# A change to a kernel

A Trainium2 kernel in raw Bass. Each change is traced through the code before it is run; then its result is given, and at the end why.

## The inputs

From the reference program:

~~~python
kernel_name = 'mk_early_fusion_embed_d1_tok_img768_r4_3b362c'
~~~

The reference program's inputs, by name, type and shape:

~~~text
x: float32 [8, 3, 128, 128]
x_txt: int32 [8, 128]
itok_BS_0_4999: int32 [8, 128]
mask_BS_i0_1: int32 [8, 128]
pos_BS: int32 [8, 128]
L0_tok_patch_w: float32 [192, 3, 16, 16]
L0_tok_patch_b: float32 [192]
L0_tok_ln_g: float32 [192]
L0_tok_ln_b: float32 [192]
L0_tok_qkv_w: float32 [192, 576]
L0_tok_qkv_b: float32 [576]
L0_tok_proj_w: float32 [192, 192]
L0_tok_proj_b: float32 [192]
L0_tok_ff1_w: float32 [192, 768]
L0_tok_ff1_b: float32 [768]
L0_tok_ff2_w: float32 [768, 192]
L0_tok_ff2_b: float32 [192]
L0_txt_word_table: float32 [30522, 192]
L0_txt_domain_table: float32 [1250, 128]
L0_txt_pos_table: float32 [128, 192]
L0_txt_type_table: float32 [2, 192]
L0_txt_proj_w: float32 [192, 128]
L0_txt_proj_b: float32 [192]
L0_txt_ln_gamma: float32 [192]
L0_txt_ln_beta: float32 [192]
L0_attn_ln1_g: float32 [192]
L0_attn_ln1_b: float32 [192]
L0_attn_attn_qkv_w: float32 [192, 576]
L0_attn_attn_qkv_b: float32 [576]
L0_attn_attn_proj_w: float32 [192, 192]
L0_attn_attn_proj_b: float32 [192]
L0_attn_ssm_qkv_w: float32 [192, 576]
L0_attn_ssm_qkv_b: float32 [576]
L0_attn_ssm_out_w: float32 [192, 192]
L0_attn_ssm_out_b: float32 [192]
L0_attn_ssm_ln_g: float32 [192]
L0_attn_ssm_ln_b: float32 [192]
L0_attn_out_w: float32 [192, 192]
L0_attn_out_b: float32 [192]
L0_attn_mlp_w1: float32 [192, 768]
L0_attn_mlp_b1: float32 [768]
L0_attn_mlp_w2: float32 [768, 192]
L0_attn_mlp_b2: float32 [192]
L0_attn_lnm_g: float32 [192]
L0_attn_lnm_b: float32 [192]
L0_ffn_gate_w: float32 [16, 192]
L0_ffn_shared_wg: float32 [2, 192, 768]
L0_ffn_shared_wu: float32 [2, 192, 768]
L0_ffn_shared_wd: float32 [2, 768, 192]
L0_ffn_wg: float32 [16, 192, 768]
L0_ffn_wu: float32 [16, 192, 768]
L0_ffn_wd: float32 [16, 768, 192]
~~~

## The kernel

This version passes the check below. Parts that the changes do not touch are left out, as marked.

~~~python
import numpy as np
import concourse.bass as bass
from concourse import mybir
from contextlib import ExitStack
F32 = mybir.dt.float32
I32 = mybir.dt.int32
U32 = mybir.dt.uint32
ALU = mybir.AluOpType
ACT = mybir.ActivationFunctionType
AX = mybir.AxisListType
B = 8
IMG = 64
TXT = 128
L = IMG + TXT
D = 192
DM = 128
DR = D - DM
REST = (slice(DR, DM), slice(0, DR))
FF = 768
FM = FF // 128
NH, DH = 12, 16
HG = NH // 4
NI = B * IMG
IT = NI // 128
PAIRS = B // 2
PT = 2 * L
TP = PT // 128
NT = PAIRS * TP
NTOK = B * L
# ... lines 30 to 32 left out
RF = TOPK * NTOK // 128
# ... lines 34 to 36 left out
FR = RF // RR
# ... lines 38 to 46 left out
GROUPS = PAIRS * HG
HP = NH // 2
TURNED_HEADS = [4 * (k % HG) + k // HG for k in list(range(0, NH, 2)) + list(range(1, NH, 2))]
WARM = 18
VB0 = 4 * HP * DH
VA, V2A, VT, V2T, VI = range(5)
VB = 5
UP_BANKS = (5, 6, 7, 5, 6, 7)
DOWN_BANKS = (7, 5, 6)
CHUNKS = ((0, 0), (1, 0), (0, 1), (1, 1), (0, 2), (1, 2))
EARLY = 4
COLS = {}
_c = 0
for _name, _n in [("tok_ln_g", 2), ("tok_ln_b", 2), ("tok_ff1_b", FM), ("tok_ff2_b", 2), ("tok_q_b", HG),
                  ("tok_k_b", HG), ("tok_v_b", 2), ("tok_proj_b", 2), ("ln1_g", 2), ("ln1_b", 2), ("q_b", 3), ("k_b", 3),
                  ("attn_proj_b", 2), ("ssm_ln_g", 2), ("ssm_ln_b", 2),
                  ("lnm_g", 2), ("lnm_b", 2), ("mlp_b1", FM), ("iota", 1), ("kind", 1)]:
    COLS[_name] = _c
    _c += _n
NCOL = _c
ROWS = {}
_c = 0
# ... lines 69 to 72 left out
def build(nc, a, out):
    ctx = ExitStack()
    with ctx:
# ... lines 76 to 79 left out
        ident = sb("ident", [128, 128])
        ones = sb("ones", [1, 512])
        cols = sb("cols", [128, NCOL])
# ... lines 83 to 109 left out
        minus_half = sb("minus_half", [128, 4])
# ... lines 111 to 114 left out
        h_sb = sb("h_sb", [128, IT + B, D])
        acc = sb("acc", [128, NT, D])
        X = sb("X", [128, 2, NTOK])
        chosen = sb("chosen", [128, TOPK, NT, E_R])
        weight = sb("weight", [128, TOPK, NT])
        earlier = sb("earlier", [128, 128])
# ... lines 121 to 124 left out
        st_in = sb("st_in", [128, IT + B, 6])
        mv_in = sb("mv_in", [128, IT + B, 2])
        ve_in = sb("ve_in", [128, IT + B])
        rs_in = sb("rs_in", [128, IT + B])
# ... lines 129 to 131 left out
        PS = ctx.enter_context(nc.psum_tensor("PS", [128, 8, 512], F32))
# ... lines 133 to 143 left out
        names = """patch_mm a_ve a_rs a_z a_zT a_x a_ff1 a_h a_ff2 a_y a_mm a_q a_k a_vmm a_v a_pb a_s a_sub a_exp
            a_pT a_ptc a_o a_on a_oT a_at a_pj a_x1 a_hmm h_img
            t_hot t_dT t_dc t_pm t_rd t_ve t_rs t_z t_g h_txt
            p_ve1 p_rs1 p_x p_ve2 p_rs2 p_z p_zT p_xn
# ... lines 148 to 155 left out
        S = {n: sem(n) for n in names}
        scr = ExitStack()
        def tb(name, shape, dt=F32):
            return scr.enter_context(nc.sbuf_tensor(name, shape, dt))
# ... lines 160 to 165 left out
        y1T = tb("y1T", [128, 2, NI])
        words = tb("words", [128, B, D])
        aTA = tb("aTA", [128, 2, NI])
        ptA = tb("ptA", [128, HP, 128])
        w_patch = tb("w_patch", [128, FM, D])
        patches = tb("patches", [128, FM, NI])
        place = tb("place", [128, B * TXT], I32)
        place_hot = tb("place_hot", [128, B, TXT])
        kind = tb("kind", [2, B * TXT], I32)
        kind_hot = tb("kind_hot", [2, B, TXT])
        dom = tb("dom", [128, B, 128])
        w_txt = tb("w_txt", [128, D])
        w_pos = tb("w_pos", [128, D])
        w_kind = tb("w_kind", [2, D])
        b_kind = tb("b_kind", [2, D])
        domT = tb("domT", [128, B, 128])
        w_tqk = tb("w_tqk", [128, HG, 3, 128])
        w_tv = tb("w_tv", [128, 2, D])
        pe_tab = tb("pe_tab", [128, 2, IMG])
        gam_txt = tb("gam_txt", [128, D])
        bet_txt = tb("bet_txt", [128, D])
        tq = tb("tq", [128, HG, NI])
        tk = tb("tk", [128, HG, NI])
        pA = tb("pA", [128, 2, NH, IMG])
        zA = tb("zA", [128, IT, D])
        oA = tb("oA", [128, IT, D])
        tv = tb("tv", [128, B, HP, DH + 1])
        mxA = tb("mxA", [128, NH])
        rcA = tb("rcA", [128, NH])
        pb2 = tb("pb2", [128, 2])
        ids = tb("ids", [128, 2, B], I32)
        mvT = tb("mvT", [128, B, 2])
        veT = tb("veT", [128, B])
        rsT = tb("rsT", [128, B])
        stT = tb("stT", [128, 6])
# ... lines 201 to 210 left out
        va = tb2("va", [128, 2 * 2 * VB * NH, HS])
# ... lines 212 to 233 left out
        before = tb3("before", [128, NT, E_R])
# ... lines 235 to 268 left out
        def col(name, i=0, n=128):
            return cols[0:n, COLS[name] + i:COLS[name] + i + 1]
        def row(name, n=D):
            return rows[0:1, ROWS[name]:ROWS[name] + n]
        def values_at(p, s, kind, lo=0, hi=128, n=DH, count=1):
            at = (((p % 2) * 2 + s) * VB + kind) * NH
            return va[lo:hi, at:at + count * NH, 0:n]
        def first_rows(p, kind, at):
            o = (p % 2) * 2 * VB * NH
            v = va[at:at + 1, o:o + 2 * VB * NH, 0:DH].rearrange("p (s k) e -> p s k e", s=2)
            return v[:, :, kind * NH:kind * NH + NH, :]
        def project_place(p, k):
            return k if p == 0 or k == 2 else 1 - k
        def normal_at(t):
            p, k = divmod(t, TP)
            return p if k == 0 else IT + 2 * p + k - 1
        def head_rows(g, r, linear):
            first = (32 * (r // 2) if not linear else 64 + 32 * (r // 2)) if g == 2 else 64 * g + 32 * (r // 2)
            return slice(first, first + 32), 2 if g == 2 else (1 if linear else 0)
# ... lines 288 to 307 left out
        def slots_of(r, k):
            first = [r * FR + k] if k < FR else [r * 2 + RF, r * 2 + (RF + 1)]
            return [slice(i, i + 1) if isinstance(i, int) else bass.ds(i, 1) for i in first]
# ... lines 311 to 321 left out
        def _(sp):
            for dst, name in ((w_patch, "w_patch"), (patches, "patches")):
                sp.dma_start(dst[:, :, :], a[name]).then_inc(ld_patch, 16)
            for dst, name in ((ident, "ident"), (cols, "cols"), (rows, "rows")):
                sp.dma_start(dst[:, :], a[name]).then_inc(ld_const, 16)
            sp.dma_start(place[:, :], a["place"].broadcast_to([128, B * TXT])).then_inc(ld_txt, 16)
            sp.dma_start(kind[:, :], a["kind"].broadcast_to([2, B * TXT])).then_inc(ld_txt, 16)
# ... lines 329 to 332 left out
            for dst, name in ((pe_tab, "pe_tab"), (w_tff2, "w_tff2"), (w_tv, "w_tv"), (w_tproj, "w_tproj")):
# ... lines 334 to 349 left out
            sp.dma_start(x_slots.rearrange("(i p) d -> p i d", p=128),
                         zeros[:, :].rearrange("p (o d) -> p o d", o=1).broadcast_to([128, RT, D])).then_inc(S["zeroed"], 16)
# ... lines 352 to 371 left out
            for i in range(NT):
                sp.wait_ge(S["o_done"], i + 1)
                p, t = divmod(i, TP)
                if t == 0:
                    for k in range(2):
                        sp.dma_start(out[2 * p + k, 0:IMG, :], acc[IMG * k:IMG * k + IMG, i, :]).then_inc(stored, 16)
                else:
                    sp.dma_start(out[2 * p + t - 1, IMG:L, :], acc[:, i, :]).then_inc(stored, 16)
            sp.wait_ge(stored, 16 * 2 * B)
        @block.gpsimd
        def _(pool):
            pool.dma_start(ids[:, :, :], a["ids"]).then_inc(ld_idx, 16)
            pool.memset(ones[:, :], 1.0).then_inc(set_up, 1)
            pool.memset(minus_half[:, :], -0.5).then_inc(set_up, 1)
# ... lines 386 to 389 left out
            def fetch(dst, table, j):
                for b in range(B):
# ... lines 392 to 396 left out
            for i in range(IT):
                pool.wait_ge(S["a_ve"], i + 1)
                pool.tensor_tensor(rs[:, i:i + 1], ve[:, i:i + 1], minus_half[:, 0:1], ALU.pow).then_inc(S["a_rs"], 1)
            fetch(words, "word_table", 1)
            def text_gain(b):
                pool.wait_ge(S["t_z"], b + 1)
                pool.tensor_tensor(words[:, b, :], words[:, b, :], gam_txt[:, :], ALU.mult).then_inc(S["t_g"], 1)
# ... lines 404 to 415 stand in the diff
            pool.memset(sm[:, :, :], NEG).then_inc(set_up, 1)
            pool.memset(pb[:, :, :, SQ:PT], 0.0)
# ... lines 418 to 434 stand in the diff
                pool.tensor_tensor(rs[:, 0:TP], ve[:, 0:TP], minus_half[:, 0:TP], ALU.pow).then_inc(S[r], 1)
            def phi(p, k):
                at = 4 * p + k + 1
                chunk = 1 + k // 2
                half = slice(0, 128) if k < 2 else slice(DR, 128)
                n = half.stop - half.start
                e = ee[half, k % 2, :]
# ... lines 442 to 445 left out
                pool.tensor_tensor(carrier_p[half, :], minus_half[half, 0:1], minus_half[half, 1:2], ALU.add)
# ... lines 447 to 449 left out
                if k % 2:
                    pool.tensor_tensor(km[half, chunk, :], km[half, chunk, :], e, ALU.add).then_inc(S["phi"], 1)
                else:
                    pool.tensor_tensor(rt[half, :], rt[half, :], e, ALU.add).then_inc(S["phi_s"], 1)
                    pool.wait_ge(S["phi_s"], 2 * p + k // 2 + 1)
                    for odd in range(2):
                        ins = pool.tensor_tensor(qm[half, odd, chunk, :], rt[half, :],
                                                 parity[half, 2 + odd:3 + odd].broadcast_to([n, PT]), ALU.mult)
# ... lines 458 to 465 left out
            for q in range(PAIRS + 1):
# ... lines 467 to 479 left out
                if q == 0:
                    pool.wait_ge(S["p_z"], B + IT)
                    pool.tensor_tensor(h_sb[:, :, :], h_sb[:, :, :],
                                       b_m2[:, :].rearrange("p (o d) -> p o d", o=1).broadcast_to([128, NT, D]), ALU.add
                                       ).then_inc(S["pool_step"], 1)
                    pool.wait_ge(S["fold_v"], 1)
                    pool.tensor_tensor(acc[:, :, :], acc[:, :, :],
                                       const[:, :].rearrange("p (o d) -> p o d", o=1).broadcast_to([128, NT, D]), ALU.add
                                       ).then_inc(S["pool_step"], 1)
                    pool.wait_ge(S["pool_step"], 1)
                else:
# ... lines 491 to 493 left out
                    pool.tensor_tensor(hx[:, 1:TP, :], h_sb[:, IT + 2 * p:IT + 2 * p + 2, :], res[:, 1:TP, :], ALU.add
# ... lines 495 to 525 left out
        def _(act):
            act.wait_ge(ld_const, 48)
            act.wait_ge(set_up, 2)
            act.activation(carrier_a[:, 13:14], minus_half[:, 0:1], ACT.Gelu_apprx_tanh)
            for k in range(2):
                act.wait_ge(S["t_dT"], k + 1)
                act.activation(domT[:, 4 * k:4 * k + 4, :], PS[:, 6 + k, :].rearrange("p (b t) -> p b t", b=4), ACT.Copy).then_inc(S["t_dc"], 1)
            def gelu_tanh(base):
                for m in range(FM):
                    bank = m % 4 if base == 0 else 2 + m % 4
                    act.wait_ge(S["a_ff1"], base + m + 1)
                    act.activation(h1T[:, m, :], PS[:, bank, :], ACT.Gelu_apprx_tanh, bias=col("tok_ff1_b", m)
                                   ).then_inc(S["a_h"], 1)
            gelu_tanh(0)
            act.wait_ge(S["a_ff2"], 2)
            act.activation(y1T[:, 1, :], PS[:, 5, :], ACT.Identity, bias=col("tok_ff2_b", 1)).then_inc(S["a_y"], 1)
            for g in range(HG):
# ... lines 543 to 567 stand in the diff
                for c in range(2):
                    seqs = X[:, c, :].rearrange("p (b s) -> p b s", s=L)
                    ins = act.activation(seqs[:, 4 * n:4 * n + 4, IMG:L], PS[:, c, :].rearrange("p (b s) -> p b s", b=4),
                                         ACT.Identity, bias=col("ln1_b", c), scale=col("ln1_g", c))
                ins.then_inc(S["p_xn"], 1)
            def images_out(i, n, banks):
                act.wait_ge(S["p_zT"], 2 + min(i, 1) + 1)
                for c in range(2):
                    seqs = X[:, c, :].rearrange("p (b s) -> p b s", s=L)
                    ins = act.activation(seqs[:, 2 * i:2 * i + 2 * n, 0:IMG], PS[:, banks[c], 0:128 * n].rearrange("p (b s) -> p b s", s=IMG),
# ... lines 578 to 587 left out
            def keys_out(chunk, bank, rows):
                act.activation(km[rows, chunk, :], PS[rows, bank, 0:PT], ACT.Identity, bias=cols[rows, COLS["k_b"] + chunk:COLS["k_b"] + chunk + 1]
                               ).then_inc(S["k_out"], 1)
            def exponents(p, k, bank, rows):
                c = COLS["q_b" if k % 2 == 0 else "k_b"] + 1 + k // 2
# ... lines 593 to 596 left out
                act.activation(ee[rows, k % 2, :], PS[rows, bank, 0:PT], ACT.Exp, bias=cols[rows, c:c + 1]).then_inc(S["phi_e"], 1)
            def project_out(p, k, banks):
# ... lines 599 to 603 left out
                elif k == 1:
                    exponents(p, 0, a, slice(0, 128))
                    exponents(p, 1, b, slice(0, 128))
                else:
                    keys_out(2, b, slice(0, DR))
                    even_queries(p, 2, a, slice(0, DR))
                    exponents(p, 2, a, slice(DR, 128))
                    exponents(p, 3, b, slice(DR, 128))
            def weights_out(u, hh):
# ... lines 613 to 615 left out
                act.activation(pts[:, hh, :], PS[:, 2, 0:PT], ACT.Copy).then_inc(S["pT_out"], 1)
            def weights(u, hh):
# ... lines 618 to 620 left out
                for t, at in enumerate((slice(0, 128), slice(128, 256), slice(256, SQ + 1))):
                    e = act.activation(pb[:, u % 2, hh, at], sm[:, hh, at], ACT.Exp, bias=nm[:, hh, t:t + 1])
                e.then_inc(S["exp_out"], 1)
            def group_out(G, y):
# ... lines 625 to 627 left out
                act.activation(o_raw[:, y, :], PS[:, 3 + y, 0:PT], ACT.Copy).then_inc(S[("o_soft", "o_lin")[y]], 1)
            def attention_out(p):
# ... lines 630 to 633 left out
                act.activation(aoX[:, 1, :], flat[:, 0:2 * PT], ACT.Copy).then_inc(S["aT_out"], 1)
                act.activation(aoX[:, 0, 0:PT], flat[:, 2 * PT:3 * PT], ACT.Copy).then_inc(S["aT_out"], 1)
                act.activation(mix[DR:128, :], flat[DR:128, 3 * PT:4 * PT], ACT.Copy).then_inc(S["aT_out"], 1)
            def linear_turned(p):
                act.wait_ge(S["z1_mm"], p + 1)
                act.activation(zX[:, 1, :], PS[:, 7, 0:PT], ACT.Copy).then_inc(S["z1_out"], 1)
                act.activation(mix[0:DR, :], PS[0:DR, 6, 0:PT], ACT.Copy).then_inc(S["z1_out"], 1)
# ... lines 641 to 651 left out
            def inputs_turned(p):
                act.wait_ge(S["c_x3T"], p + 1)
                act.activation(X[:, :, PT * p:PT * p + PT], PS[:, 6:8, 0:PT], ACT.Copy).then_inc(S["c_x3s"], 1)
            def step(q, j):
# ... lines 656 to 659 left out
                if j == 4 and q >= 1:
                    act.activation(carrier_a[:, 2 * p + 1:2 * p + 2], minus_half[:, 0:1], ACT.Exp)
                if j == 1 and q == 0:
                    act.wait_ge(S["fold_mm"], 2)
                    act.activation(w_po[:, 0, :], PS[:, 5, 0:D], ACT.Copy).then_inc(S["fold_a"], 1)
                    act.activation(w_po[DR:128, 2, :], PS[DR:128, 6, 0:D], ACT.Copy).then_inc(S["fold_a"], 1)
                elif j == 1:
                    attention_out(p)
                elif j == 2 and q >= 1:
# ... lines 669 to 672 left out
                if j == 0 and q < PAIRS:
                    act.wait_ge(S["su_mm"], q + 1)
                    act.activation(first_rows(q, VI, CH), PS[CH:CH + 1, 7, 0:2 * D].rearrange("p (s h e) -> p s h e", s=2, e=DH), ACT.Copy
                                   ).then_inc(S["vi_row"], 1)
                elif j == 4 and q + 1 < PAIRS:
# ... lines 678 to 708 left out
            def silu_loop(first, rounds):
                with act.Fori(0, rounds) as r:
                    for k in range(2):
                        act.wait_ge(S["e_up"], r * 2 + (first + k + 1))
                        act.wait_ge(S["e_gu"], r * 2 + (first + k - 1))
                        act.activation(sg[:, (first + k) % 2, :], PS[:, (first + k) % 2, :], ACT.Silu).then_inc(S["e_sg"], 1)
            def table_of(function, place):
                act.activation(carrier_a[:, place:place + 1], minus_half[:, 0:1], function)
# ... lines 717 to 734 left out
            table_of(ACT.Exp, 11)
            act.wait_ge(S["c_ls"], 1)
            act.activation(lg[:, :, :], lg[:, :, :], ACT.Exp).then_inc(S["c_ex"], 1)
# ... lines 738 to 741 left out
            def tokens_out(i, j):
                act.wait_ge(S["r_xT"], i + 1)
                act.activation(xt[:, j, :, :], PS[:, 6 + j, 0:2 * 128].rearrange("p (c t) -> p c t", c=2), ACT.Copy
                               ).then_inc(S["r_xe"], 1)
            def results_out(i, n, j):
# ... lines 747 to 749 left out
                act.activation(ys[:, j, :], PS[:, 4 + j, 0:D], ACT.Copy).then_inc(S["r_ye"], 1)
# ... lines 751 to 772 left out
        def _(dve):
# ... lines 774 to 776 left out
            def link(ins, alone=False):
                links[0] += 1
                ins.then_inc(vs, 1)
                dve.wait_ge(vs, links[1] + links[0])
                if alone:
                    carry()
# ... lines 783 to 787 left out
            dve.tensor_scalar(phi_b[:, :], cols[:, COLS["q_b"]:COLS["q_b"] + 6], 1e-4, None, ALU.add)
            for i in range(IT):
                dve.wait_ge(S["patch_mm"], i + 1)
                statistics(PS[:, i, 0:D], i, 1e-5, st[:, 0, :], mv, ve).then_inc(S["a_ve"], 1)
            for i in range(IT):
# ... lines 793 to 803 left out
            dve.wait_ge(S["a_zT"], IT)
            for c in range(2):
                dve.scalar_tensor_tensor(xT[:, c, :].rearrange("p (b s) -> p b s", s=IMG),
                                         PS[:, 4 + c, :].rearrange("p (b s) -> p b s", s=IMG), col("tok_ln_g", c),
                                         pe_tab[:, c:c + 1, :].broadcast_to([128, B, IMG]), ALU.mult, ALU.add).then_inc(S["a_x"], 1)
            def text_sum(b):
# ... lines 810 to 812 left out
                dve.tensor_tensor(words[:, b, :], PS[:, 6 + b // 2 % 2, D * (b % 2):D * (b % 2) + D], words[:, b, :], ALU.add
                                  ).then_inc(S["t_rd"], 1)
                dve.wait_ge(S["t_rd"], b + 1)
# ... lines 816 to 818 left out
                dve.tensor_scalar(words[:, b, :], words[:, b, :], mvT[:, b, 0:1], rsT[:, b:b + 1], ALU.subtract, ALU.mult
                                  ).then_inc(S["t_z"], 1)
            def text_sums(*seqs):
                for b in seqs:
                    text_sum(b)
            def text_norms(*seqs):
                for b in seqs:
                    text_norm(b)
# ... lines 827 to 848 stand in the diff
            def z_in(t):
                return zA[:, t, :] if t < IT else words[:, t - IT, :]
            def norm_statistics(src, tiles, done):
                for t in tiles:
                    ins = dve.bn_stats(st_in[:, t, :], src(t))
                link(ins, True)
                for t in tiles:
                    ins = dve.bn_aggr(mv_in[:, t, :], st_in[:, t, :])
                link(ins)
                at = slice(tiles[0], tiles[-1] + 1)
                dve.tensor_scalar(ve_in[:, at], mv_in[:, at, 1], 1e-5, None, ALU.add).then_inc(S[done], 1)
            def norm_apply(src, dst, tiles, n, ready, done):
                dve.wait_ge(S[ready], n + 1)
                for t in tiles:
                    dve.tensor_scalar(dst(t), src(t), mv_in[:, t, 0:1], rs_in[:, t:t + 1], ALU.subtract, ALU.mult
                                      ).then_inc(S[done], 1)
            def in_h(t):
# ... lines 866 to 891 stand in the diff
                    dve.wait_ge(S["a_on"], i)
                rc = rcA[:, :].rearrange("p (a k o) -> p a k o", a=2, o=1)
# ... lines 894 to 905 stand in the diff
                    k = (i * VB + kind_of) * NH
                    dve.memset(va[at:at + 1, k:k + NH, DH:DH + 1], n)
                k = (i * VB + V2T) * NH
                dve.memset(va[0:CH, k:k + NH, 0:DH + 1], 0.0)
            dve.wait_ge(ld_attn, 15 * 16)
            link(dve.tensor_scalar(q_be[:, :], cols[:, COLS["q_b"]:COLS["q_b"] + 3], parity[:, 0:1], None, ALU.mult))
            dve.tensor_tensor(const_b[:, :], cols[:, COLS["attn_proj_b"]:COLS["attn_proj_b"] + 2],
                              cols[:, COLS["ssm_ln_b"]:COLS["ssm_ln_b"] + 2], ALU.add).then_inc(S["set_b"], 1)
            dve.wait_ge(S["set_b"], 1)
# ... lines 915 to 931 stand in the diff
                if 1 <= i <= IT:
                    image_norm(i - 1)
                if i >= 2:
                    image_last_norm(i - 2)
            def odd_queries(chunk, bank, rows):
                c = COLS["q_b"] + chunk
                dve.tensor_scalar(qm[rows, 1, chunk, :], PS[rows, bank, 0:PT], cols[rows, c:c + 1], parity[rows, 1:2],
# ... lines 939 to 945 left out
            def project_out(p, k, banks):
# ... lines 947 to 951 left out
                elif k == 1:
# ... lines 953 to 955 left out
                else:
                    odd_queries(2, a, slice(0, DR))
                    phi_linear(p, 2, a, slice(DR, 128))
                    dve.wait_ge(S["pj_mm"], at + 2)
                    phi_linear(p, 3, b, slice(DR, 128))
            def values_out(p, s, banks):
# ... lines 962 to 967 left out
                dve.tensor_tensor(values_at(p, s, VT), PS[:, tail, 0:D].rearrange("p (k e) -> p k e", e=DH), bias[:, 0:NH, :], ALU.add)
                dve.tensor_tensor(values_at(p, s, V2T, CH), PS[CH:128, tail, D:2 * D].rearrange("p (k e) -> p k e", e=DH),
                                  bias[CH:128, NH:2 * NH, :], ALU.add).then_inc(S["v_out"], 1)
# ... lines 971 to 986 left out
            def in_acc(p):
                return lambda t: acc[:, TP * p + t, :]
            def heads_out(G):
# ... lines 990 to 996 left out
                dve.tensor_tensor(oN[:, :, 64 * g:64 * g + 64].rearrange("p k (r e) -> p k r e", e=DH),
                                  o[:, :, 0:DH].rearrange("p (k r) e -> p k r e", r=4),
                                  rd[:, :].rearrange("p (k r o) -> p k r o", r=4, o=1).broadcast_to([128, 6, 4, DH]), ALU.mult
# ... lines 1000 to 1002 left out
            def state_read(p):
# ... lines 1004 to 1006 left out
                dve.tensor_tensor(res[:, :, :], PS[:, 5:8, 0:D],
                                  b_so[:, :].rearrange("p (o d) -> p o d", o=1).broadcast_to([128, TP, D]), ALU.add
# ... lines 1009 to 1022 left out
            def step(q, j):
                u, p = UNITS * q + j, q - 1
                if q < PAIRS:
# ... lines 1026 to 1029 left out
                    dve.copy_predicated(sm[:, :, 0:SQ], keep[:, :].rearrange("p (o k) -> p o k", o=1).broadcast_to([128, 2, SQ]),
                                        PS[:, 0:2, 0:SQ]).then_inc(S["ab_read"], 1)
                    dve.wait_ge(S["ab_read"], TURN["s", q, j] + 1)
                    dve.reduce_max(nm[:, :, 0:2], sm[:, :, 0:256].rearrange("p h (t k) -> p h t k", t=2), AX.X, negate=True)
                    dve.reduce_max(nm[:, :, 2:3], sm[:, :, 256:SQ + 1].rearrange("p h (t k) -> p h t k", t=1), AX.X, negate=True
# ... lines 1035 to 1138 left out
            for k in range(TOPK):
                top, first, hot = r1[:, 2 + k, :], r1[:, 0, :], chosen[:, k, :, :]
# ... lines 1141 to 1186 left out
            for k in range(TOPK):
                link(dve.tensor_tensor(pick[:, :, :], at_slot[:, :, :], chosen[:, k, :, :], ALU.mult))
                link(dve.reduce_sum(slot_f[:, k, :], pick[:, :, :], AX.X))
            dve.tensor_copy(slot[:, :, :], slot_f[:, :, :]).then_inc(S["d_slot"], 1)
            add_shared(0, (2, 3))
            link(dve.tensor_tensor(passed[:, :, :], to_all(ends_row[0:1, :], SLOTS),
                                   slot_no[:, :].rearrange("p (i o) -> p i o", o=1).broadcast_to([1, SLOTS, 2 * E_R]), ALU.is_le))
            link(dve.reduce_sum(expert_f[:, 0, :], passed[:, :, :], AX.X))
# ... lines 1195 to 1234 left out
        def _(pe):
# ... lines 1236 to 1239 left out
            def turn_split(low, high, src):
                pe.transpose(low, src[:, 0:DM], ident[:, :])
                return pe.transpose(high, src[:, DR:D], ident[:, :])
# ... lines 1243 to 1247 left out
            for i in range(IT):
                accumulate(PS[:, i, 0:D], [(patches[:, j, 128 * i:128 * i + 128], w_patch[:, j, :]) for j in range(FM)]
                           + [(ones[:, 0:128], row("patch_b"))]).then_inc(S["patch_mm"], 1)
            for k in range(2):
                pe.wait_ge(gathered[k], 64)
                for b in range(4):
                    mm = pe.transpose(PS[:, 6 + k, 128 * b:128 * b + 128], dom[:, 4 * k + b, :], ident[:, :])
                mm.then_inc(S["t_dT"], 1)
            for i in range(IT):
                pe.wait_ge(S["a_z"], i + 1)
                at = slice(128 * i, 128 * i + 128)
                turn_split(PS[:, 4, at], PS[:, 5, at], zA[:, i, :]).then_inc(S["a_zT"], 1)
            def text_terms(k):
                if k < 2:
                    pe.wait_ge(S["t_dc"], k + 1)
                    pe.wait_ge(S["t_hot"], 1)
                    pe.wait_ge(ld_txt, 8 * 16)
                else:
                    pe.wait_ge(S["t_rd"], 2 * k - 2)
                for b in (2 * k, 2 * k + 1):
                    mm = accumulate(PS[:, 6 + k % 2, D * (b % 2):D * (b % 2) + D],
                                    [(domT[:, b, :], w_txt[:, :]), (place_hot[:, b, :], w_pos[:, :]), (kind_hot[:, b, :], w_kind[:, :])])
                mm.then_inc(S["t_pm"], 1)
            def in_pairs(w, k, x, a, b, done):
                pe.matmul(PS[:, a, :], w[:, k, 0, :], x[:, 0, :], start=True, stop=False, skip_group_check=True)
                pe.matmul(PS[:, b, :], w[:, k, 1, :], x[:, 1, :], start=True, stop=False, skip_group_check=True)
                pe.matmul(PS[:, a, :], w[DR:128, k, 2, :], x[DR:128, 1, :], start=False, stop=True, skip_group_check=True
                          ).then_inc(S[done], 1)
                pe.matmul(PS[:, b, :], w[0:DR, k, 2, :], x[0:DR, 0, :], start=False, stop=True, skip_group_check=True
# ... lines 1277 to 1282 left out
            text_terms(0)
            pe.wait_ge(ld_tok, 7 * 16)
            pe.wait_ge(S["a_x"], 2)
            tok_up(xT, 0, 0)
            for m in range(FM):
                pe.wait_ge(S["a_h"], m + 1)
                for c in range(2):
                    mm = pe.matmul(PS[:, 4 + c, :], w_tff2[:, m, DR * c:DR * c + 128], h1T[:, m, :], start=(m == 0), stop=(m == FM - 1),
                                   skip_group_check=True)
# ... lines 1292 to 1300 stand in the diff
            for c in range(2):
                pe.matmul(PS[:, 4 + c, VB0:VB0 + 1], w_tproj[:, c, :], col("tok_v_b", c), start=True, stop=False,
                          skip_group_check=True)
            for c, rows_c in enumerate(REST):
# ... lines 1305 to 1358 stand in the diff
                        for half in range(2):
                            keys = slice(64 * half, 64 * half + 64)
# ... lines 1361 to 1367 stand in the diff
            for c, rows_c in enumerate(REST):
                pe.matmul(PS[:, 2 + c, :], w_tproj[rows_c, 2, :], aTA[rows_c, 1 - c, :], start=False, stop=True, skip_group_check=True
                          ).then_inc(S["a_pj"], 1)
            def turn_text(n):
                pe.wait_ge(S["p_z"], 4 * n + 4)
                if n >= 1:
                    pe.wait_ge(S["p_xn"], n)
                for b in range(4 * n, 4 * n + 4):
                    at = slice(128 * (b % 4), 128 * (b % 4) + 128)
                    mm = turn_split(PS[:, 0, at], PS[:, 1, at], words[:, b, :])
                mm.then_inc(S["p_zT"], 1)
            pe.wait_ge(S["a_x1"], 2)
            tok_up(y1T, FM, 2)
            turn_text(0)
            for i in range(IT):
# ... lines 1383 to 1389 left out
                pe.matmul(PS[:, 6 + i % 2, 0:128], y1T[:, 0, at], ident[:, :], start=False, stop=False, skip_group_check=True)
                pe.matmul(PS[:, 6 + i % 2, 128:D], y1T[DR:128, 1, at], ident[DR:128, DR:128], start=False, stop=True, skip_group_check=True
# ... lines 1392 to 1394 left out
            def turn_images(first, last, banks):
                for i in range(first, last + 1):
                    pe.wait_ge(S["p_z"], B + i + 1)
                    at = slice(128 * (i - first), 128 * (i - first) + 128)
                    mm = turn_split(PS[:, banks[0], at], PS[:, banks[1], at], zA[:, i, :])
# ... lines 1400 to 1402 left out
            def project(p, k, banks, between=None):
                at = slice(PT * p, PT * p + PT)
                a, b = banks
                pe.matmul(PS[:, a, 0:PT], w_qk[:, k, 0, :], X[:, 0, at], start=True, stop=False, skip_group_check=True)
                pe.matmul(PS[:, b, 0:PT], w_qk[:, k, 1, :], X[:, 1, at], start=True, stop=False, skip_group_check=True)
                if between is not None:
                    between()
                pe.matmul(PS[:, a, 0:PT], w_qk[DR:128, k, 2, :], X[DR:128, 1, at], start=False, stop=True, skip_group_check=True
                          ).then_inc(S["pj_mm"], 1)
                pe.matmul(PS[:, b, 0:PT], w_qk[0:DR, k, 2, :], X[0:DR, 0, at], start=False, stop=True, skip_group_check=True
                          ).then_inc(S["pj_mm"], 1)
            def project_values(p, s, banks):
                a, b = banks
                first = PT * p + L * s
                head, tail = slice(first, first + 128), slice(first + CH, first + L)
                pe.matmul(PS[:, a, 0:2 * D], X[:, 0, head], w_v[:, 0, :], start=True, stop=False, skip_group_check=True)
                pe.matmul(PS[:, b, 0:2 * D], X[:, 1, tail], w_v[:, 1, :], start=True, stop=False, skip_group_check=True)
                pe.matmul(PS[:, a, 0:2 * D], X[DR:128, 1, head], w_v[DR:128, 2, :], start=False, stop=True, skip_group_check=True
                          ).then_inc(S["v_mm"], 1)
                pe.matmul(PS[:, b, 0:2 * D], X[0:DR, 0, tail], w_v[0:DR, 2, :], start=False, stop=True, skip_group_check=True
# ... lines 1423 to 1433 left out
            def scores(q, j):
                g, odd = divmod(j, 2)
                first = PT * q
# ... lines 1437 to 1450 left out
            def linear_scores(q, j):
                g, s = divmod(j, 2)
                first = L * s
                for r in (0, 2, 1, 3):
                    rows, chunk = head_rows(g, r, True)
                    pe.matmul(PS[:, r // 2, L * (r % 2):L * (r % 2) + 128], km[rows, chunk, first:first + 128],
                              qm[rows, r % 2, chunk, first + CH:first + L], start=True, stop=True)
                for c in (0, 2):
                    for r in (0, 2, 1, 3):
                        rows, chunk = head_rows(g, r, True)
                        at = slice(first + CH * c, first + CH * c + CH)
# ... lines 1462 to 1464 left out
            def turn_weights(u, hh):
# ... lines 1466 to 1468 left out
                for t in range(TP):
                    at = slice(128 * t, 128 * t + 128)
                    mm = pe.transpose(PS[:, 2, at], pb[:, u % 2, hh, at], ident[:, :])
# ... lines 1472 to 1784 left out
            def turn_tokens(n, j):
                pe.wait_ge(S[f"r_x{j}"], n * 16 + 16)
                turn_split(PS[:, 6 + j, 0:128], PS[:, 6 + j, 128:256], xs[:, j, :]).then_inc(S["r_xT"], 1)
# ... lines 1788 to 1896 left out
    tqkv, tb = i["L0_tok_qkv_w"], i["L0_tok_qkv_b"]
# ... lines 1898 to 1978 left out
~~~

## The check

Each version is built for the chip and then run in the instruction-level simulator with its race detector on. The run must end, and the outputs must be finite and agree with the reference within bounds. A version can fail by a data race, a semaphore race, a deadlock, NaN or inf, wrong values, a read of memory that it has not written, or a refusal by the build. The simulator fills memory that was never written with NaN and refuses most reads of bytes that still belong to an earlier tile.

## Change 1, to the kernel above

~~~diff
--- before.py
+++ after.py
@@ -404,12 +404,30 @@
                 pool.wait_ge(S["t_g"], b + 1)
                 pool.tensor_tensor(h_sb[:, IT + b, :], words[:, b, :], bet_txt[:, :], ALU.add).then_inc(S["h_txt"], 1)
             pool.wait_ge(ld_txt, 8 * 16)
-            for b in range(B):
+            def text_power(b):
                 pool.wait_ge(S["t_ve"], b + 1)
                 pool.tensor_tensor(rsT[:, b:b + 1], veT[:, b:b + 1], minus_half[:, 0:1], ALU.pow).then_inc(S["t_rs"], 1)
-                if b >= 1:
-                    text_gain(b - 1)
-            text_gain(B - 1)
+            def norm_power(n, k, tiles):
+                pool.wait_ge(S[f"p_ve{k}"], n + 1)
+                pool.tensor_tensor(rs_in[:, tiles], ve_in[:, tiles], minus_half[:, 0:1].broadcast_to([128, tiles.stop - tiles.start]),
+                                   ALU.pow).then_inc(S[f"p_rs{k}"], 1)
+            first_half, second_half = slice(IT, IT + B // 2), slice(IT + B // 2, IT + B)
+            for b in range(4):
+                text_power(b)
+            text_gain(0)
+            text_gain(1)
+            text_power(4)
+            text_power(5)
+            text_gain(2)
+            text_gain(3)
+            text_gain(4)
+            norm_power(0, 1, first_half)
+            text_gain(5)
+            text_power(6)
+            text_power(7)
+            text_gain(6)
+            text_gain(7)
+            norm_power(0, 2, first_half)
             pool.wait_ge(S["t_pm"], 4)
             pool.memset(va[:, :, DH:DH + 1], 1.0)
             pool.memset(va[:, :, DH + 1:HS], 0.0).then_inc(set_up, 1)
@@ -418,17 +436,13 @@
             for y, eps in enumerate((0.0, 1e-4)):
                 ins = pool.memset(eps_sum[:, 12 * y:12 * y + 12], eps)
             ins.then_inc(set_up, 1)
-            def norm_power(n, k, tiles):
-                pool.wait_ge(S[f"p_ve{k}"], n + 1)
-                pool.tensor_tensor(rs_in[:, tiles], ve_in[:, tiles], minus_half[:, 0:1].broadcast_to([128, tiles.stop - tiles.start]),
-                                   ALU.pow).then_inc(S[f"p_rs{k}"], 1)
-            norm_power(0, 1, slice(IT, IT + B))
-            norm_power(0, 2, slice(IT, IT + B))
+            norm_power(1, 1, second_half)
+            norm_power(1, 2, second_half)
             for i in range(IT + 1):
                 if i < IT:
-                    norm_power(1 + i, 1, slice(i, i + 1))
+                    norm_power(2 + i, 1, slice(i, i + 1))
                 if i >= 1:
-                    norm_power(i, 2, slice(i - 1, i))
+                    norm_power(1 + i, 2, slice(i - 1, i))
             pool.wait_ge(ld_attn, 15 * 16)
             def deviations(v, r, n):
                 pool.wait_ge(S[v], n + 1)
@@ -543,25 +557,37 @@
                 act.wait_ge(S["a_mm"], 2 * g + 2)
                 act.activation(tk[:, g, :], PS[:, (2 * g) % 4 + 1, :], ACT.Identity, bias=col("tok_k_b", g)).then_inc(S["a_k"], 1)
             act.activation(carrier_a[:, 14:15], minus_half[:, 0:1], ACT.Exp)
-            for k in range(2):
+            def image_values_out(k):
                 act.wait_ge(S["a_vmm"], k + 1)
                 act.activation(tv[:, 4 * k:4 * k + 4, :, 0:DH], PS[:, 4 + k, 0:VB0].rearrange("p (w k e) -> p w k e", w=4, e=DH), ACT.Copy
                                ).then_inc(S["a_v"], 1)
-            def outputs_out(i):
-                act.wait_ge(S["a_oT"], i + 1)
-                act.activation(aTA[:, :, 128 * i:128 * i + 128], PS[:, 7, 256:512].rearrange("p (c t) -> p c t", c=2),
-                               ACT.Copy).then_inc(S["a_at"], 1)
-            for i in range(IT):
+            def image_exponents(i):
                 act.wait_ge(S["a_sub"], i + 1)
                 act.activation(pA[:, i % 2, :, :], pA[:, i % 2, :, :], ACT.Exp).then_inc(S["a_exp"], 1)
+            def image_weights_out(i):
                 act.wait_ge(S["a_pT"], i + 1)
                 if i >= 1:
                     act.wait_ge(S["a_o"], i)
                 act.activation(ptA[:, :, :].rearrange("p h q -> p (h q)"),
                                PS[:, 4:6, :].rearrange("p a b -> p (a b)")[:, 0:HP * 128], ACT.Copy).then_inc(S["a_ptc"], 1)
-                if i >= 1:
-                    outputs_out(i - 1)
-            outputs_out(IT - 1)
+            def outputs_out(i):
+                act.wait_ge(S["a_oT"], i + 1)
+                act.activation(aTA[:, :, 128 * i:128 * i + 128], PS[:, 5, 256:512].rearrange("p (c t) -> p c t", c=2),
+                               ACT.Copy).then_inc(S["a_at"], 1)
+            image_values_out(0)
+            image_exponents(0)
+            image_values_out(1)
+            image_weights_out(0)
+            image_exponents(1)
+            image_weights_out(1)
+            image_exponents(2)
+            outputs_out(0)
+            image_weights_out(2)
+            image_exponents(3)
+            outputs_out(1)
+            image_weights_out(3)
+            outputs_out(2)
+            outputs_out(3)
             act.activation(carrier_a[:, 15:16], minus_half[:, 0:1], ACT.Gelu_apprx_tanh)
             def text_out(n):
                 act.wait_ge(S["p_zT"], n + 1)
@@ -827,22 +853,18 @@
             text_sums(0, 1)
             dve.wait_ge(S["a_ff2"], 1)
             dve.tensor_scalar(y1T[:, 0, :], PS[:, 4, :], col("tok_ff2_b", 0), None, ALU.add).then_inc(S["a_y"], 1)
-            text_sums(2, 3)
-            text_norms(0, 1)
-            for g in range(HG):
+            def image_queries(g):
                 dve.wait_ge(S["a_mm"], 2 * g + 1)
                 dve.tensor_scalar(tq[:, g, :], PS[:, (2 * g) % 4, :], col("tok_q_b", g), DH ** -0.5, ALU.add, ALU.mult
                                   ).then_inc(S["a_q"], 1)
-            text_sums(4, 5)
-            text_norms(2, 3)
             def less_maximum(i):
                 dve.wait_ge(S["a_s"], i + 1)
-                sc = PS[:, 0:4, 0:HG * IMG].rearrange("p r (g k) -> p r g k", k=IMG)
-                link(dve.reduce_max(mxA[:, :].rearrange("p (r g) -> p r g", r=4), sc, AX.X))
+                sc = PS[:, 2 * (i % 2):2 * (i % 2) + 2, 0:HP * IMG].rearrange("p a (h k) -> p a h k", k=IMG)
+                link(dve.reduce_max(mxA[:, :].rearrange("p (a h) -> p a h", a=2), sc, AX.X))
                 if i >= 2:
                     dve.wait_ge(S["a_pT"], i - 1)
-                dve.tensor_tensor(pA[:, i % 2, :, :].rearrange("p (r g) k -> p r g k", r=4), sc,
-                                  mxA[:, :].rearrange("p (r g o) -> p r g o", r=4, o=1).broadcast_to([128, 4, HG, IMG]),
+                dve.tensor_tensor(pA[:, i % 2, :, :].rearrange("p (a h) k -> p a h k", a=2), sc,
+                                  mxA[:, :].rearrange("p (a h o) -> p a h o", a=2, o=1).broadcast_to([128, 2, HP, IMG]),
                                   ALU.subtract).then_inc(S["a_sub"], 1)
             def tile_of(t):
                 return TP * t if t < IT else TP * ((t - IT) // 2) + 1 + (t - IT) % 2
@@ -866,26 +888,11 @@
                 return h_sb[:, t, :]
             def in_acc(t):
                 return acc[:, tile_of(t), :]
-            text_tiles = range(IT, IT + B)
-            less_maximum(0)
-            text_sums(6, 7)
-            dve.wait_ge(S["a_pb"], 2)
-            dve.wait_ge(S["a_v"], 2)
-            dve.tensor_tensor(pb2[:, :], PS[:, 4:6, VB0], cols[:, COLS["tok_proj_b"]:COLS["tok_proj_b"] + 2], ALU.add
-                              ).then_inc(S["a_pb"], 1)
-            for i in range(IT):
-                if i + 1 < IT:
-                    dve.wait_ge(S["a_sub"], i + 1)
-                    less_maximum(i + 1)
-                if i == 0:
-                    text_norms(4, 5, 6, 7)
-                elif i == 1:
-                    dve.wait_ge(S["h_txt"], B)
-                    norm_statistics(in_h, text_tiles, "p_ve1")
-                elif i == 2:
-                    norm_apply(in_h, in_acc, text_tiles, 0, "p_rs1", "p_x")
-                    dve.wait_ge(S["p_x"], B)
-                    norm_statistics(in_acc, text_tiles, "p_ve2")
+            first_half, second_half = range(IT, IT + B // 2), range(IT + B // 2, IT + B)
+            def less_next_maximum(i):
+                dve.wait_ge(S["a_sub"], i)
+                less_maximum(i)
+            def image_outputs(i):
                 dve.wait_ge(S["a_o"], i + 1)
                 o = PS[:, 6:8, 0:HP * (DH + 1)].rearrange("p a (k e) -> p a k e", e=DH + 1)
                 if i >= 1:
@@ -894,12 +901,43 @@
                 link(dve.reciprocal(rc, o[:, :, :, DH:DH + 1]))
                 dve.tensor_tensor(oA[:, i, :].rearrange("p (a k e) -> p a k e", a=2, e=DH), o[:, :, :, 0:DH],
                                   rc.broadcast_to([128, 2, HP, DH]), ALU.mult).then_inc(S["a_on"], 1)
+            text_sums(2, 3)
+            text_norms(0, 1)
+            text_sums(4, 5)
+            text_norms(2, 3)
+            image_queries(0)
+            text_norms(4, 5)
+            image_queries(1)
+            dve.wait_ge(S["h_txt"], B // 2)
+            norm_statistics(in_h, first_half, "p_ve1")
+            text_sums(6, 7)
+            norm_apply(in_h, in_acc, first_half, 0, "p_rs1", "p_x")
+            image_queries(2)
+            dve.wait_ge(S["a_pb"], 2)
+            dve.tensor_tensor(pb2[:, :], PS[:, 4:6, VB0], cols[:, COLS["tok_proj_b"]:COLS["tok_proj_b"] + 2], ALU.add
+                              ).then_inc(S["a_pb"], 1)
+            less_maximum(0)
+            text_norms(6, 7)
+            dve.wait_ge(S["p_x"], B // 2)
+            norm_statistics(in_acc, first_half, "p_ve2")
+            less_next_maximum(1)
+            less_next_maximum(2)
+            image_outputs(0)
+            less_next_maximum(3)
+            image_outputs(1)
+            image_outputs(2)
+            image_outputs(3)
+            norm_apply(in_acc, z_in, first_half, 0, "p_rs2", "p_z")
+            dve.wait_ge(S["h_txt"], B)
+            norm_statistics(in_h, second_half, "p_ve1")
             dve.wait_ge(S["a_pb"], 3)
             for c in range(2):
                 dve.wait_ge(S["a_pj"], c + 1)
                 dve.scalar_tensor_tensor(y1T[:, c, :], PS[:, 2 + c, :], pb2[:, c:c + 1], xT[:, c, :],
                                          ALU.add, ALU.add).then_inc(S["a_x1"], 1)
-            norm_apply(in_acc, z_in, text_tiles, 0, "p_rs2", "p_z")
+            norm_apply(in_h, in_acc, second_half, 1, "p_rs1", "p_x")
+            dve.wait_ge(S["p_x"], B)
+            norm_statistics(in_acc, second_half, "p_ve2")
             dve.wait_ge(set_up, 6)
             for i in range(4):
                 for kind_of, at, n in ((VA, 0, 1.0 + CH), (VT, 0, 1.0 + CH), (VI, CH, 2.0 * CH)):
@@ -915,17 +953,18 @@
             dve.tensor_copy(const_all[:, :, :], const_b[:, :].rearrange("p (c o) -> p c o", o=1).broadcast_to([128, 2, 128]))
             dve.tensor_scalar(w_po[:, 1, :], w_out[:, 1, :], col("ssm_ln_g", 1), None, ALU.mult)
             dve.tensor_scalar(w_po[0:DR, 2, :], w_out[0:DR, 2, :], col("ssm_ln_g", 0, DR), None, ALU.mult).then_inc(S["set_b"], 1)
+            norm_apply(in_acc, z_in, second_half, 1, "p_rs2", "p_z")
             def image_sum(i):
                 dve.wait_ge(S["a_hmm"], i + 1)
                 dve.tensor_tensor(h_sb[:, i, :], PS[:, 6 + i % 2, 0:D], b_ff2[:, :], ALU.add).then_inc(S["h_img"], 1)
                 dve.wait_ge(S["h_img"], i + 1)
                 norm_statistics(in_h, range(i, i + 1), "p_ve1")
             def image_norm(i):
-                norm_apply(in_h, in_acc, range(i, i + 1), 1 + i, "p_rs1", "p_x")
+                norm_apply(in_h, in_acc, range(i, i + 1), 2 + i, "p_rs1", "p_x")
                 dve.wait_ge(S["p_x"], B + i + 1)
                 norm_statistics(in_acc, range(i, i + 1), "p_ve2")
             def image_last_norm(i):
-                norm_apply(in_acc, z_in, range(i, i + 1), 1 + i, "p_rs2", "p_z")
+                norm_apply(in_acc, z_in, range(i, i + 1), 2 + i, "p_rs2", "p_z")
             for i in range(IT + 2):
                 if i < IT:
                     image_sum(i)
@@ -1292,9 +1331,11 @@
                     if m == FM - 1:
                         mm.then_inc(S["a_ff2"], 1)
             text_terms(1)
+            text_terms(2)
             pe.wait_ge(S["a_y"], 2)
             for g in range(HG):
                 if g == 2:
+                    text_terms(3)
                     pe.wait_ge(S["a_q"], 1)
                     pe.wait_ge(S["a_k"], 1)
                 in_pairs(w_tqk, g, y1T, (2 * g) % 4, (2 * g) % 4 + 1, "a_mm")
@@ -1305,54 +1346,56 @@
                 pe.matmul(PS[:, 4 + c, VB0:VB0 + 1], w_tproj[rows_c, 2, :],
                           cols[rows_c, COLS["tok_v_b"] + 1 - c:COLS["tok_v_b"] + 2 - c],
                           start=False, stop=True, skip_group_check=True).then_inc(S["a_pb"], 1)
-            for k in range(2):
-                for w in range(4 * k, 4 * k + 4):
-                    for half in range(2):
-                        pe.matmul(PS[64 * half:64 * half + 64, 4 + k, 96 * (w % 4):96 * (w % 4) + 96], y1T[:, 0, IMG * w:IMG * w + IMG],
-                                  w_tv[:, 0, 96 * half:96 * half + 96], start=(w % 4 == 0), stop=False, skip_group_check=True)
-            for k in range(2):
-                for w in range(4 * k, 4 * k + 4):
-                    for half in range(2):
-                        mm = pe.matmul(PS[64 * half:64 * half + 64, 4 + k, 96 * (w % 4):96 * (w % 4) + 96],
-                                       y1T[DR:128, 1, IMG * w:IMG * w + IMG], w_tv[DR:128, 1, 96 * half:96 * half + 96],
-                                       start=False, stop=True, skip_group_check=True)
-                mm.then_inc(S["a_vmm"], 1)
-            text_terms(2)
+            def img_values():
+                for k in range(2):
+                    for w in range(4 * k, 4 * k + 4):
+                        for half in range(2):
+                            pe.matmul(PS[64 * half:64 * half + 64, 4 + k, 96 * (w % 4):96 * (w % 4) + 96], y1T[:, 0, IMG * w:IMG * w + IMG],
+                                      w_tv[:, 0, 96 * half:96 * half + 96], start=(w % 4 == 0), stop=False, skip_group_check=True)
+                for k in range(2):
+                    for w in range(4 * k, 4 * k + 4):
+                        for half in range(2):
+                            mm = pe.matmul(PS[64 * half:64 * half + 64, 4 + k, 96 * (w % 4):96 * (w % 4) + 96],
+                                           y1T[DR:128, 1, IMG * w:IMG * w + IMG], w_tv[DR:128, 1, 96 * half:96 * half + 96],
+                                           start=False, stop=True, skip_group_check=True)
+                    mm.then_inc(S["a_vmm"], 1)
             def img_scores(i):
-                if i >= 1:
-                    pe.wait_ge(S["a_sub"], i)
+                if i >= 2:
+                    pe.wait_ge(S["a_sub"], i - 1)
                 for w in range(2):
                     at = 128 * i + IMG * w
-                    for r in range(4):
-                        for g in range(HG):
-                            mm = pe.matmul(PS[IMG * w:IMG * w + IMG, r, IMG * g:IMG * g + IMG],
+                    for g in range(HG):
+                        for r in (0, 2, 1, 3):
+                            first = HG * IMG * (r % 2) + IMG * g
+                            mm = pe.matmul(PS[IMG * w:IMG * w + IMG, 2 * (i % 2) + r // 2, first:first + IMG],
                                            tq[32 * r:32 * r + DH, g, at:at + IMG], tk[32 * r:32 * r + DH, g, at:at + IMG],
                                            start=True, stop=True)
                 mm.then_inc(S["a_s"], 1)
             def img_turn_outputs(i):
                 pe.wait_ge(S["a_on"], i + 1)
-                turn_split(PS[:, 7, 256:384], PS[:, 7, 384:512], oA[:, i, :]).then_inc(S["a_oT"], 1)
+                pe.wait_ge(S["a_ptc"], min(i + 2, IT))
+                if i >= 1:
+                    pe.wait_ge(S["a_at"], i)
+                turn_split(PS[:, 5, 256:384], PS[:, 5, 384:512], oA[:, i, :]).then_inc(S["a_oT"], 1)
             pe.wait_ge(S["a_q"], HG)
             pe.wait_ge(S["a_k"], HG)
-            img_scores(0)
-            text_terms(3)
-            pe.wait_ge(S["a_v"], 2)
-            pe.wait_ge(S["a_pb"], 3)
-            for i in range(IT):
-                if i + 1 < IT:
-                    img_scores(i + 1)
+            def img_turn_weights(i):
                 pe.wait_ge(S["a_exp"], i + 1)
                 if i >= 1:
                     pe.wait_ge(S["a_ptc"], i)
+                else:
+                    pe.wait_ge(S["a_v"], 2)
+                if i >= 2:
+                    pe.wait_ge(S["a_at"], i - 1)
                 for k in range(HP):
                     mm = pe.transpose(PS[:, 4 + k // 4, 128 * (k % 4):128 * (k % 4) + 128],
                                       pA[:, i % 2, 2 * k:2 * k + 2, :].rearrange("p h k -> p (h k)"), ident[:, :])
                 mm.then_inc(S["a_pT"], 1)
-                if i >= 1:
-                    img_turn_outputs(i - 1)
-                    pe.wait_ge(S["a_at"], i)
+            def img_outputs(i):
+                if i == 0:
+                    pe.wait_ge(S["t_rd"], B)
                 else:
-                    pe.wait_ge(S["t_rd"], B)
+                    pe.wait_ge(S["a_on"], i)
                 pe.wait_ge(S["a_ptc"], i + 1)
                 for k in range(HP):
                     for w in range(2):
@@ -1361,7 +1404,24 @@
                             mm = pe.matmul(PS[IMG * w:IMG * w + IMG, 6 + half, (DH + 1) * k:(DH + 1) * (k + 1)],
                                            ptA[keys, k, IMG * w:IMG * w + IMG], tv[keys, 2 * i + w, k, :], start=True, stop=True)
                 mm.then_inc(S["a_o"], 1)
-            img_turn_outputs(IT - 1)
+            img_scores(0)
+            pe.wait_ge(S["a_pb"], 3)
+            img_values()
+            img_scores(1)
+            img_turn_weights(0)
+            img_scores(2)
+            img_outputs(0)
+            img_turn_weights(1)
+            img_scores(3)
+            img_turn_outputs(0)
+            img_outputs(1)
+            img_turn_weights(2)
+            img_turn_outputs(1)
+            img_outputs(2)
+            img_turn_weights(3)
+            img_turn_outputs(2)
+            img_outputs(3)
+            img_turn_outputs(3)
             pe.wait_ge(S["a_at"], IT)
             for c in range(2):
                 pe.matmul(PS[:, 2 + c, :], w_tproj[:, c, :], aTA[:, c, :], start=True, stop=False, skip_group_check=True)
~~~

### Trace

1. Diff in order.
 - Pool: text powers and gains are interleaved by hand. Text norms become two halves, `norm_power(0,*)` and `norm_power(1,*)`. Image norms move to n = 2+i.
 - ACT: image value copies, exponents, weight copies and output copies are listed by hand. Turned outputs are read from bank 5, columns 256:512, instead of bank 7.
 - DVE: `less_maximum` reads banks 2*(i%2) and the next one, 384 columns each. Sums, norms, queries and `pb2` are reordered. Norms run over tiles 4..7 and 8..11.
 - DVE tail: the second half's last norm follows the constants. Image indices move by one.
 - PE: `text_terms(2)` and `text_terms(3)` move earlier, `img_values` moves after `img_scores(0)`, scores use two alternating bank pairs, and turned outputs go to bank 5.

2. Pool against DVE on text. Powers 0..3 need t_ve=4, which sums 0..3 give. DVE norms 0,1 need t_rs=2, and gains 0,1 need t_z=2. Powers 4,5 need t_ve=6; DVE runs `text_sums(4, 5)` before `text_norms(2, 3)`. Gains 2..4 need t_z=5, given by norms 2..5. DVE then waits h_txt>=4, which gain 3 supplies. `norm_power(0, 1, first_half)` meets p_ve1=1. Gain 5 needs t_z=6. Powers 6,7 need sums 6,7, which precede DVE's wait on p_rs1. Gains 6,7 need norms 6,7, and `norm_power(0, 2)` meets p_ve2=1. No cycle appears.

3. Do the text terms reach DVE in time? `text_terms(2)` waits t_rd>=2 and refills bank 6 after sums 0,1. `text_terms(3)` waits t_rd>=4 and refills bank 7 after sums 2,3. DVE reaches both without needing in_pairs g=2. At g=2, a_q>=1 comes from `image_queries(0)`, which needs only a_mm>=1 and norms 2,3. It closes.

4. `pb2`: PE's two small groups raise a_pb to 2 in banks 4,5, column 384. DVE waits for 2, reads, and raises it to 3. PE runs `img_scores(0)` in banks 0,1 and waits for 3 before `img_values()` writes banks 4,5. That replaces the removed DVE wait on a_v, so no cross-engine conflict exists there. The value groups start once per bank and half at w%4=0; later windows find cleared bits and overwrite, then the second pass adds. Starting after the read of column 384 is harmless.

5. Score layout. For r=3, g=2, the bank is base+1 and `first` = 192+128 = 320, ending at 384. DVE's h is 3*(r%2)+g and a is r//2, giving flat head 3r+g, the same as the old `(r g)` order. Reuse: scores 0 take banks 0,1 after a_q and a_k reach 3. Scores 1 take 2,3. Scores 2 wait a_sub>=1, scores 3 wait a_sub>=2. Each old reader is covered. pA[0] for i=2 waits a_pT>=1; mxA is protected by `less_next_maximum`'s a_sub wait.

6. Could the two row tiles sharing a bank collide? The loop `for r in (0, 2, 1, 3)` gives rows 0, 64, 32, 96 and banks b, b+1, b, b+1. Formerly each row tile had its own bank. The Trainium skill's PSUM page says TensorE writes from different row tiles into one bank and quadrant at once collide. Neighbouring matmuls here alternate banks, but rows 0 and 32 share bank b with one matmul between them. The TensorE page states that matmuls start and end in program order, yet that row tiles overlap in time. Nothing printed waits between them. No value depends on the order, since the columns are disjoint and nothing accumulates. Whether the check's detector counts this pairing inside one queue is not shown. This stays an open hardware risk.

7. The attention pipeline, trip 0: PE turns weights 0 after a_exp=1 and a_v=2, then scores 2. `img_outputs(0)` needs t_rd=8 and a_ptc=1. ACT supplies values 0, exponent 0, values 1, weights 0. PE turns weights 1 with a_exp=2, a_ptc=1. DVE has done maxima 1 and 2 (a_s=3, a_pT=1), then outputs 0 with a_o=1.

8. Middle trip: `img_turn_outputs(0)` needs a_on=1 and a_ptc>=2. ACT's `image_weights_out(1)` needs a_pT=2 and a_o=1, both already issued by PE. Outputs 1 need a_on=1, a_ptc=2. Weights 2 need a_exp=3, a_ptc=2, a_at>=1; ACT runs exponents 2 and outputs 0 next. ACT weights 2 then need a_pT=3, a_o=2, both met. DVE maximum 3 needs a_s=4, which precedes turned outputs 0 on PE.

9. Last trip: PE weights 3 need a_exp=4, a_at=2, a_ptc=3. ACT's exponent 3 and output 1 precede its weights 3 and require a_sub=4 and a_oT=2, which exist. Turned outputs 2 need a_ptc=4, which requires a_o=3, issued earlier. Output 3 and its turn follow with a_on=4, a_at=3. The chain ends.

10. Bank 5 shared between weight columns 0:256 and output columns 256:512: before turned output i, a_ptc>=min(i+2,4) closes ACT's read of weights i+1, and a_at>=i closes the earlier output read. Before weights i, a_at>=i-1 closes outputs i-2. Turned outputs i-1 come after weights i in PE order, so no ACT read overlaps a PE write. Final tok_up over banks 2..5 follows a_at=4 and a_x1=2.

11. Banks 6,7: outputs 0 wait t_rd=8, and outputs i wait a_on>=i, so DVE's reads are over. Bank 7's upper half no longer takes the turned outputs.

12. Norm counts. First half: p_x=4, then p_rs2>=1 and p_z=4. Second half: p_rs1>=2, p_x=8, p_rs2>=2, p_z=8. Image 0: pool waits p_ve1>=3, and DVE waits p_rs1>=3; the last image waits 6. The second step for image 0 is `norm_power(2, 2)`, p_ve2>=3. All agree. mv_in and rs_in are rewritten only after p_x. Words 0..3 are overwritten after h_txt>=4, words 4..7 after h_txt=8. `turn_text(0)` needs p_z=4 and `turn_text(1)` 8, unchanged numbers.

13. Does DVE's set_up>=6 wait cycle with pool? Pool's memsets precede `norm_power(1, 1)` and need t_pm=4, the text powers and gains and the first-half norms, all of which DVE serves before its set_up wait, so no cycle. t_pm=4 now comes before `img_values`; if va, sm or pb lay over w_tv, that would matter. The allocation order and other waits are left out. Pool does additionally pass p_ve2>=1, after a_s>=1, so in_pairs is done by then.

14. Weighing: counts, layouts and handshakes close. The riskiest new access is bank 5, closed by `pe.wait_ge(S["a_ptc"], min(i + 2, IT))` and the a_at waits. Remaining doubts are row tiles sharing a score bank and the unseen overlay. The forecast is a pass with moderate confidence.

Verdict before the run: it passes the check (chance of passing: 66 in 100).

### Result

The version failed with a data race.

~~~text
PsumBankConflict: PSUM bank conflict (core 0): PE WRITE(PS) and the earlier PE WRITE(PS) both use PSUM bank 0, partitions 0-31, and nothing orders them: the earlier instruction is PE instruction #127 and engine PE is only synchronized with PE instructions through #122. PSUM collision: two Tensor Engine matmuls from different row tiles (stationary operands at SBUF partitions 0 and 32, tiling mode 32x64) write the same PSUM bank quadrant (partitions 0-63 and 0-63) without ordering. The PE array runs different row tiles of one tiling mode concurrently; on trn2 this is NRT error 1004 (PSUM_COLLISION) at 4 or more fp32 columns per matmul and silently wrong sums at 1-2 columns.
Prior Instruction I-3751 :  PE Matmult wait:S[a_k]>=3 out=[dt.float32@PS_set:[[4096, 64], [1, 64]]] in=[dt.float32@tk_set:[[1536, 16], [1, 64]], dt.float32@tq_set:[[1536, 16], [1, 64]]] start_tensor_calc=True stop_tensor_calc=True tile_size=(32, 64) tile_position=(0, 0) 
Current Instruction I-3753 :  PE Matmult out=[dt.float32@PS_set+192:[[4096, 64], [1, 64]]] in=[dt.float32@tk_set+49152:[[1536, 16], [1, 64]], dt.float32@tq_set+49152:[[1536, 16], [1, 64]]] start_tensor_calc=True stop_tensor_calc=True tile_size=(32, 64) tile_position=(32, 0) 
~~~

## Trying a fix

Step 6 found this. The message's matmuls at SBUF partitions 0 and 32 are r=0 and r=1; offset 192 is r=1's `first`, in bank 0. PE waits only for `a_k`. Two banks hold four row tiles here, so this repair orders r=1,3 after r=0,2 completes. Counting `a_s` twice per tile keeps both bank pairs.

~~~diff
--- before.py
+++ after.py
@@ -859,5 +859,5 @@
                                   ).then_inc(S["a_q"], 1)
             def less_maximum(i):
-                dve.wait_ge(S["a_s"], i + 1)
+                dve.wait_ge(S["a_s"], 2 * i + 2)
                 sc = PS[:, 2 * (i % 2):2 * (i % 2) + 2, 0:HP * IMG].rearrange("p a (h k) -> p a h k", k=IMG)
                 link(dve.reduce_max(mxA[:, :].rearrange("p (a h) -> p a h", a=2), sc, AX.X))
@@ -1363,13 +1363,16 @@
                 if i >= 2:
                     pe.wait_ge(S["a_sub"], i - 1)
-                for w in range(2):
-                    at = 128 * i + IMG * w
-                    for g in range(HG):
-                        for r in (0, 2, 1, 3):
-                            first = HG * IMG * (r % 2) + IMG * g
-                            mm = pe.matmul(PS[IMG * w:IMG * w + IMG, 2 * (i % 2) + r // 2, first:first + IMG],
-                                           tq[32 * r:32 * r + DH, g, at:at + IMG], tk[32 * r:32 * r + DH, g, at:at + IMG],
-                                           start=True, stop=True)
-                mm.then_inc(S["a_s"], 1)
+                for odd in range(2):
+                    if odd:
+                        pe.wait_ge(S["a_s"], 2 * i + 1)
+                    for w in range(2):
+                        at = 128 * i + IMG * w
+                        for g in range(HG):
+                            for r in (odd, odd + 2):
+                                first = HG * IMG * odd + IMG * g
+                                mm = pe.matmul(PS[IMG * w:IMG * w + IMG, 2 * (i % 2) + r // 2, first:first + IMG],
+                                               tq[32 * r:32 * r + DH, g, at:at + IMG], tk[32 * r:32 * r + DH, g, at:at + IMG],
+                                               start=True, stop=True)
+                    mm.then_inc(S["a_s"], 1)
             def img_turn_outputs(i):
                 pe.wait_ge(S["a_on"], i + 1)
~~~

Within each half, every bank receives one row tile; the wait at `2 * i + 1` separates the halves, and `a_sub` separates tile i from tile i+2. DVE waits for `2 * i + 2`, so it reads complete scores. PE waits only for its own earlier increment, which adds no cycle. Remaining risks are a user of `a_s` in left-out lines, and a second fault behind the first, such as the memory under `va`. A pass is likelier than not. Chance of passing: 80 in 100.

The patched version passed the check.

The run confirms that splitting each score call at its own `a_s` count cures the collision (not run on a chip). "PE waits only for `a_k`" is too narrow: `pe.wait_ge(S["a_q"], HG)` precedes it, though neither wait separates the two matmuls. Both score bank pairs stay; given up is the overlap of r = 0, 2 with r = 1, 3. The printed lines show no other place to mend.

## Why change 1 failed

The deciding rule is on the Trainium skill's PSUM page: different row tiles of one tiling mode must not write one bank and quadrant unsynchronised. Before the change, row tile r wrote bank r, so no two shared a bank.

The fault is one that a chip meets: the PSUM page reports a measured error 1004 at four or more fp32 columns, and these matmuls write 64. This kernel on a chip: not run.

The trace in hindsight. Step 6 found the pair and the right rule, then left the matter as "an open hardware risk", and step 14 forecast a pass. Step 14 also called bank 5 the riskiest new access; the score banks were. It left open whether the checker counts a pair on one queue and forecast as if it did not, although the check runs with a race detector and lists a data race among the failures.

Its sentence "No value depends on the order" is no comfort either. The PSUM page makes simultaneous access to the bank the fault, whatever the columns, and reports wrong sums for narrow matmuls. Program order is no protection, since the TensorE page has row tiles overlapping. The patched version therefore needed a wait on a completed matmul's count or an explicit drain, although both matmuls stand on one queue.

The printed code showed the convention. `linear_scores` keeps the same `(0, 2, 1, 3)` order with bank `r // 2`, but its rows come from `32 * (r // 2)`, so bank and row tile change together. `img_outputs` likewise ties bank `6 + half` to `keys`.

To carry over. When a change packs small-K matmuls into fewer PSUM banks, list the start partition of the operands, the bank and the output quadrants for each. Two different row tiles of one tiling mode in one bank and quadrant without synchronisation are a fault, even on the single TensorE queue and with disjoint columns.
